# A change to a kernel

A Trainium2 kernel in Tile for eight cores. Each change is traced through the code before it is run; then its result is given, and at the end why.

## The inputs

From the reference program:

~~~python
kernel_name = 'mk_prb_d2_jaxref_r4_18b752'
~~~

The reference program's inputs, by name, type and shape, before any split over the cores:

~~~text
L0_attn_x: bfloat16 [8, 512, 256]
L0_attn_W_DKV: bfloat16 [256, 64]
L0_attn_W_UK: bfloat16 [64, 256]
L0_attn_W_UV: bfloat16 [64, 256]
L0_attn_W_UQ: bfloat16 [256, 256]
L0_attn_W_O: bfloat16 [256, 256]
L0_ffn_w1_w: bfloat16 [1024, 256]
L0_ffn_w1_s: bfloat16 [1024]
L0_ffn_w2_w: bfloat16 [1024, 256]
L0_ffn_w2_s: bfloat16 [1024]
L0_ffn_h1_w: bfloat16 [1024, 1024]
L0_ffn_h1_s: bfloat16 [1024]
L0_ffn_h2_w: bfloat16 [1024, 1024]
L0_ffn_h2_s: bfloat16 [1024]
L0_ffn_w3_w: bfloat16 [256, 1024]
L0_ffn_w3_s: bfloat16 [256]
L1_attn_Wqkv: bfloat16 [768, 256]
L1_attn_Wout: bfloat16 [256, 256]
L1_attn_Wpos: bfloat16 [16, 4]
L1_attn_coeffs: bfloat16 [4, 101]
L1_ffn_controller: bfloat16 [256, 16, 4]
L1_ffn_f1: bfloat16 [256, 16, 4, 64]
L1_ffn_f2: bfloat16 [16, 4, 64, 256]
L1_ffn_bias: bfloat16 [16, 4, 64]
~~~

## The kernel

This version passes the check below. Parts that the changes do not touch are left out, as marked.

~~~python
import numpy as np
import ml_dtypes
import concourse.bass as bass
import concourse.tile as tile
from concourse import mybir
from concourse.replica_groups import get_cc_xor_peer_info
BF = mybir.dt.bfloat16
F32 = mybir.dt.float32
I32 = mybir.dt.int32
A = mybir.ActivationFunctionType
OP = mybir.AluOpType
AX = mybir.AxisListType
_SHIFT = 20.0
_SUM_MIN = 1e-25
_SUM_MAX = 1e30
_BIAS_MAX = 15.0
_BATCH = ("core_a", "core_b", "hbm")
def input_shard_spec():
    return {"L0_attn_x": (_BATCH, None, None)}
def _const_bf16():
    c = np.zeros((128, 128 + 128 + 1024 + 32), np.float32)
    p = np.arange(128)
    c[:, 0:128] = np.eye(128)
    c[:, 128:256] = (np.arange(128)[None, :] >= p[:, None])
    u = np.abs(np.arange(1024) - 511).astype(np.float32)
    idx = np.round((u / np.float32(511)) * np.float32(127))
    idx = np.clip(idx, 0, 127)
    c[:, 256:288] = (p[:, None] // 16 == np.arange(32)[None, :])
    c[:, 288:1312] = np.maximum(idx[None, :] - p[:, None], 0) * (p[:, None] < 101)
    return c.astype(ml_dtypes.bfloat16)
def _const_f32():
    p = np.arange(128)
    c = np.zeros((128, 20), np.float32)
    c[:, 0] = (p // 16) % 2 == 0
    c[:, 1] = (p // 16) % 2 == 1
    c[:, 2:18] = np.linspace(0.0, 1e-6, 16, dtype=np.float32)[None, :]
    c[:, 18] = -0.5
    return c
def kernel(tc: tile.TileContext, ins: dict, outs: list) -> None:
    nc = tc.nc
# ... lines 41 to 43 left out
    b_scr = nc.dram_tensor("b_scr", [16, 1024], F32)
    e_scr = nc.dram_tensor("e_scr", [16, 1024], BF)
    i_scr = nc.dram_tensor("i_scr", [32, 64, 256], BF)
# ... lines 47 to 53 left out
    ):
        with tc.block(schedule_with_timeline_sim=True):
            def load2(name, d, cols, eng=nc.sync):
                t = wp.tile([128, 2, cols], BF, name=name)
                eng.dma_start(t[:], d.rearrange("(a p) c -> p a c", p=128))
                return t
            def loadT(name, d, rows_, cols):
                t = wp.tile([128, cols // 128, rows_], BF, name=name)
                nc.sync.dma_start_transpose(t[:], d)
                return t
            warm = rp.tile([128, 512], BF, name="warm", tag="P2")
            nc.vector.memset(warm[:], 0.0)
            wps = pmm.tile([128, 512], F32, name="mm", tag="mm")
            for _ in range(19):
                nc.tensor.matmul(wps[:], warm[:, 0:128], warm[:], start=True, stop=True)
            x_sb = ap.tile([128, 4, 256], BF, name="x_sb")
            nc.sync.dma_start(x_sb[:], ins["L0_attn_x"][:, :, :].rearrange("o (t p) d -> p (o t) d", p=128))
            ca = wp.tile([128, 288], BF, name="ca")
            nc.scalar.dma_start(ca[:], cb_d[:, 0:288])
            ident, causal, blk = ca[:, 0:128], ca[:, 128:256], ca[:, 256:288]
            cf = wp.tile([128, 20], F32, name="cf")
            nc.scalar.dma_start(cf[:], cf_d[:, :])
            maskE, maskO = cf[:, 0:1], cf[:, 1:2]
            wdkv = load2("wdkv", ins["L0_attn_W_DKV"][:, :], 64, nc.scalar)
            wuq = load2("wuq", ins["L0_attn_W_UQ"][:, :], 256, nc.scalar)
            wuk = wp.tile([64, 256], BF, name="wuk")
            nc.scalar.dma_start(wuk[:], ins["L0_attn_W_UK"][:, :])
            wuv = wp.tile([64, 256], BF, name="wuv")
# ... lines 82 to 84 left out
            rows = wp.tile([64, 128], BF, name="rows")
# ... lines 86 to 90 left out
            coef = wp.tile([4, 101], BF, name="coef")
            nc.gpsimd.dma_start(coef[:], ins["L1_attn_coeffs"][:, :])
            wposT = wp.tile([4, 16], BF, name="wposT")
            nc.gpsimd.dma_start(wposT[:], ins["L1_attn_Wpos"][:, :].rearrange("h f -> f h"), allow_slow_non_contiguous=True)
            w3s = wp.tile([128, 256], BF, name="w3s")
            nc.gpsimd.dma_start(w3s[:], ins["L0_ffn_w3_s"][:].partition_broadcast(128))
            h1T = loadT("h1T", ins["L0_ffn_h1_w"][:, :], 1024, 1024)
            cm = wp.tile([128, 1024], BF, name="cm")
# ... lines 99 to 105 left out
            def mmt(shape, dt=F32):
                return pmm.tile(shape, dt, name="mm", tag="mm")
            nh = ap.tile([128, 4], F32, name="nh")
            nc.gpsimd.memset(nh[:], -0.5)
            def transpose4(src, dst, flipped=None):
                for c in range(2):
                    ps = mmt([128, 512], BF)
                    for t in range(4):
                        nc.tensor.transpose(ps[:, 128 * t : 128 * t + 128], src[:, t, 128 * c : 128 * c + 128], ident)
                    nc.vector.tensor_copy(dst[:, c, :], ps[:])
                    if flipped is not None:
                        nc.vector.tensor_copy(
                            flipped[:, c, :].rearrange("p (t k) -> p t k", t=4),
                            ps[:].rearrange("p (t k) -> p t k", t=4)[:, :, ::-1],
                        )
            rec = ap.tile([128, 128], F32, name="rec")
            cnt = ap.tile([128, 2], BF, name="cnt")
            def count_safe(layer):
                r = rec[:, 64 * layer : 64 * layer + 64]
                ok = rp.tile([128, 64], F32, name="ok", tag="ok", bufs=2)
                nc.vector.tensor_scalar(ok[:], r, 1.0 / _SUM_MAX, None, OP.is_ge)
                nc.vector.scalar_tensor_tensor(
                    ok[:], r, 1.0 / _SUM_MIN, ok[:], OP.is_le, OP.mult, accum_out=cnt[:, layer : layer + 1]
                )
            def unsafe_flag():
                ps = mmt([1, 1])
                nc.tensor.matmul(ps[:], cnt[:, 0:1], ones[:], start=True, stop=False)
                nc.tensor.matmul(ps[:], b_ok[:], ones[0:16, :], start=False, stop=False)
                nc.tensor.matmul(ps[:], cnt[:, 1:2], ones[:], start=False, stop=True)
                flag = ap.tile([1, 1], I32, name="flag")
                nc.vector.tensor_scalar(flag[:], ps[:], 2 * 8192 + 16 - 0.5, None, OP.is_lt)
                return flag
            def safe_attention(qT, kE, kO, v_sb, ctx, causal_layer):
                band = wp.tile([128, 896], F32, name="band", tag="w1T")
                if causal_layer:
                    nc.gpsimd.memset(band[:, 0:384], 0.0)
                    nc.gpsimd.memset(band[:, 384:896], -1e30)
                    nc.vector.tensor_tensor(band[:, 384:512], causal, ident, OP.subtract)
                    nc.vector.tensor_scalar(band[:, 384:512], band[:, 384:512], -1e30, None, OP.mult)
                with tc.For_i(0, 4, 1) as qt:
                    qx = rp.tile([128, 2, 128], BF, name="qx", tag="t2", bufs=2)
                    nc.vector.tensor_copy(qx[:], qT[:, :, bass.ds(qt * 128, 128)])
                    for h in range(16):
                        c, r, par = h // 8, (h % 8) // 2, h % 2
                        kx = kO if par else kE
                        rows_ = slice(32 * r, 32 * r + 32)
                        if not causal_layer:
                            band = wp.tile([128, 896], F32, name="band", tag="w1T")
                            nc.sync.dma_start(band[:], bass.AP(b_scr, 1024 * h, [[1, 128], [1, 896]]))
                        sps = psc.tile([128, 2, 512], F32, name="sps", tag="sps")
                        nc.tensor.matmul(sps[:, 0, :], qx[rows_, c, :], kx[rows_, c, :], start=True, stop=True)
                        lgt = rp.tile([128, 512], F32, name="lgt", tag="th", bufs=2)
                        if causal_layer:
                            nc.vector.scalar_tensor_tensor(
                                lgt[:], sps[:, 0, :], 0.25, band[:, bass.ds(384 - qt * 128, 512)], OP.mult, OP.add
                            )
                        else:
                            for kt in range(4):
                                k_ = slice(128 * kt, 128 * kt + 128)
                                nc.vector.scalar_tensor_tensor(
                                    lgt[:, k_], sps[:, 0, k_], 0.25, band[:, bass.ds(384 - 128 * kt + qt * 128, 128)], OP.mult, OP.add
                                )
                        st = rp.tile([128, 4], F32, name="sst", tag="sst")
                        nc.vector.tensor_reduce(st[:, 0:1], lgt[:], AX.X, OP.max)
                        nc.vector.tensor_scalar(st[:, 1:2], st[:, 0:1], -1.0, None, OP.mult)
                        P = rp.tile([128, 512], BF, name="P", tag="P")
                        nc.scalar.activation(P[:], lgt[:], A.Exp, bias=st[:, 1:2], accum_out=st[:, 2:3])
                        nc.vector.reciprocal(st[:, 3:4], st[:, 2:3])
                        tps = mmt([128, 512], BF)
                        for kt in range(4):
                            nc.tensor.transpose(tps[:, 128 * kt : 128 * kt + 128], P[:, 128 * kt : 128 * kt + 128], ident)
                        PT = rp.tile([128, 512], BF, name="PT", tag="P")
                        nc.vector.tensor_copy(PT[:], tps[:])
                        ops = mmt([128, 16])
                        for kt in range(4):
                            nc.tensor.matmul(
                                ops[:], PT[:, 128 * kt : 128 * kt + 128], v_sb[:, kt, h, 0:16], start=kt == 0, stop=kt == 3
                            )
                        nc.vector.tensor_scalar(
                            ctx[:, bass.ds(qt, 1), 16 * h : 16 * h + 16].rearrange("p a d -> p (a d)"), ops[:], st[:, 3:4], None, OP.mult
                        )
            eps = wp.tile([128, 1], F32, name="eps")
            nc.gpsimd.memset(eps[:], 1e-5)
            shift = wp.tile([128, 1], F32, name="shift")
            nc.gpsimd.memset(shift[:], -_SHIFT)
            ones = wp.tile([128, 1], BF, name="ones")
            nc.gpsimd.memset(ones[:], 1.0)
            blkf = ap.tile([128, 8], F32, name="blkf")
            nc.vector.tensor_copy(blkf[:], blk[:, 0:8])
            sc = wp.tile([128, 64], F32, name="sc")
# ... lines 196 to 198 left out
            w1h = wp.tile([128, 8], F32, name="w1h")
            nc.vector.tensor_scalar(w1h[:], sc[:, 0:8], 0.5, None, OP.mult)
            s12 = wp.tile([128, 8], F32, name="s12")
            nc.vector.tensor_tensor(s12[:], w1h[:], sc[:, 8:16], OP.mult)
            h1s, h2s, ebias = sc[:, 16:24], sc[:, 24:32], sc[:, 32:64]
            xn0 = ap.tile([128, 4, 256], BF, name="xn0")
            xn0T = ap.tile([128, 2, 512], BF, name="xn0T")
            st0 = ap.tile([128, 4, 6], F32, name="st0")
            mv0 = ap.tile([128, 4, 2], F32, name="mv0")
            rs0 = ap.tile([128, 4], F32, name="rs0")
# ... lines 209 to 223 left out
            qT = ap.tile([128, 2, 512], BF, name="qT", bufs=2)
            kE = ap.tile([128, 2, 512], BF, name="kE", bufs=2)
            kO = ap.tile([128, 2, 512], BF, name="kO", bufs=2)
            v_sb = ap.tile([128, 4, 16, 17], BF, name="v_sb", bufs=2)
            nc.gpsimd.memset(v_sb[:, :, :, 16:17], 1.0)
            ckvT = ap.tile([64, 512], BF, name="ckvT")
            ps = mmt([64, 512])
# ... lines 231 to 233 left out
            def qk0(c):
                ps = mmt([128, 512])
                for a in range(2):
                    nc.tensor.matmul(ps[:], wuq[:, a, 128 * c : 128 * c + 128], xn0T[:, a, :], start=a == 0, stop=a == 1)
                nc.scalar.copy(qT[:, c, :], ps[:])
                ps = mmt([128, 512])
                nc.tensor.matmul(ps[:], wuk[:, 128 * c : 128 * c + 128], ckvT[:], start=True, stop=True)
                nc.scalar.activation(kE[:, c, :], ps[:], A.Copy, scale=maskE)
                nc.vector.tensor_scalar(kO[:, c, :], ps[:], maskO, None, OP.mult)
# ... lines 243 to 249 left out
            ctx = ap.tile([128, 4, 256], BF, name="ctx", bufs=2)
            def score(dst, qT, kx, rows_, c, kt, q0, W):
                nc.tensor.matmul(
                    dst, kx[rows_, c, 128 * kt : 128 * kt + 128], qT[rows_, c, q0 : q0 + W], start=True, stop=True
                )
            def pv(cps, P, v_sb, kt, q0, heads, g, qts, first, last):
                for n, i in enumerate(heads):
                    for qt in qts:
                        nc.tensor.matmul(
                            cps[:, qt, i, :],
                            P(n)[:, 128 * qt - q0 : 128 * qt - q0 + 128],
                            v_sb[:, kt, 4 * g + i, :],
                            start=first and n == 0 and qt == qts[0],
                            stop=last and n == len(heads) - 1 and qt == qts[-1],
                            skip_group_check=True,
                        )
            def keep_warm(bank):
                nc.tensor.matmul(bank, ident, cm[:, 0:512], start=True, stop=True)
            def scores4(qT, kE, kO, g, kt, q0, W, after=None):
                sps = psc.tile([128, 2, 2, 256], F32, name="sps", tag="sps")
                if after is not None or q0 == 256 and W == 256 and kt < 2:
                    keep_warm(sps[:, 0, :, :])
                for par, kx in enumerate((kE, kO)):
                    for j in range(2):
                        r = 64 * (g % 2) + 32 * j
                        score(sps[:, j, par, 0:W], qT, kx, slice(r, r + 32), g // 2, kt, q0, W)
                P = rp.tile([128, 2, 2, 256], BF, name="P", tag="P")
                e = nc.scalar.activation(P[:, :, :, 0:W], sps[:, :, :, 0:W], A.Exp, bias=shift[:], scale=0.25)
                if after is not None:
                    behind(e, after)
                return P, e
            def scores2(qT, kx, g, kt, q0, W, dense=True):
                sps = psc.tile([128, 2, 512], F32, name="sps", tag="sps")
                if not dense:
                    keep_warm(sps[:, 0, :])
                for j in range(2):
                    r = 64 * (g % 2) + 32 * j
                    score(sps[:, j, 0:W], qT, kx, slice(r, r + 32), g // 2, kt, q0, W)
                P = rp.tile([128, 2, 512], BF, name="P", tag="P")
                e = nc.scalar.activation(P[:, :, 0:W], sps[:, :, 0:W], A.Exp, bias=shift[:], scale=0.25)
                return P, e
            def behind(ins, other):
                tc.add_manual_dep(
                    ins.ins,
                    other.ins.name,
                    mybir.DependencyInfo(mybir.DependencyClass.NoSync, mybir.DependencyReason.DATA),
                    reason="order on the engine",
                )
            def finish_group(cps, g, rec, ctx):
                rg = rec[:, 16 * g : 16 * g + 16].rearrange("p (t r) -> p t r", t=4)
                nc.vector.reciprocal(rg, cps[:, :, :, 16])
                nc.vector.tensor_tensor(
                    ctx[:, :, 64 * g : 64 * g + 64].rearrange("p t (r d) -> p t r d", r=4),
                    cps[:, :, :, 0:16],
                    rg.unsqueeze(3).to_broadcast([128, 4, 4, 16]),
                    OP.mult,
                )
            state = {}
            def l0_front(g, kt):
                W = 512 - 128 * kt
# ... lines 310 to 324 left out
            def l0_back(g, kt, parts):
                if kt == 0:
                    state["cps"] = pctx.tile([128, 4, 4, 17], F32, name="cps", tag="cps")
                for n, (P, heads) in enumerate(parts):
                    pv(state["cps"], P, v_sb, kt, 128 * kt, heads, g, range(kt, 4), kt == 0 and n == 0, kt == 3)
                if kt == 3:
                    finish_group(state["cps"], g, rec[:, 0:64], ctx)
            hT = ap.tile([128, 8, 512], BF, name="hT")
            u1 = ap.tile([128, 8, 512], BF, name="u1")
            g1 = u1
            g2 = ap.tile([128, 8, 512], BF, name="g2", tag="hT")
            def ffn_in(m):
                if m % 2:
                    pair = psc.tile([128, 2, 512], F32, name="sps", tag="sps")
# ... lines 339 to 344 left out
                th = rp.tile([128, 512], F32, name="th", tag="th", bufs=2)
                nc.scalar.activation(th[:], pa, A.Tanh, scale=w1h[:, m : m + 1])
                t2 = rp.tile([128, 512], F32, name="t2", tag="t2", bufs=2)
                nc.vector.scalar_tensor_tensor(t2[:], th[:], 1.0, pa, OP.add, OP.mult)
                nc.vector.scalar_tensor_tensor(hT[:, m, :], pb, s12[:, m : m + 1], t2[:], OP.mult, OP.mult)
            def ffn_h1(m):
                ps = mmt([128, 512])
                for a in range(8):
                    nc.tensor.matmul(ps[:], h1T[:, a, 128 * m : 128 * m + 128], hT[:, a, :], start=a == 0, stop=a == 7)
                nc.vector.tensor_scalar(u1[:, m, :], ps[:], h1s[:, m : m + 1], None, OP.mult)
            b_ok = wp.tile([16, 1], BF, name="b_ok")
            E = wp.tile([128, 16, 896], BF, name="E")
            At = wp.tile([101, 16], BF, name="At")
            e_sb = ap.tile([16, 1024], BF, name="e_sb", tag="xn1F")
            def bias_rows(i):
                psb = mmt([16, 512])
                nc.tensor.matmul(psb[:], At[:], cm[0:101, 512 * i : 512 * i + 512], start=True, stop=True)
                return psb
            def position_bias():
                psA = mmt([101, 16])
                nc.tensor.matmul(psA[:], coef[:], wposT[:], start=True, stop=True)
                nc.vector.tensor_scalar(At[:], psA[:], 1.0 / 127.0, None, OP.mult)
                for i in range(2):
                    nc.scalar.activation(e_sb[:, 512 * i : 512 * i + 512], bias_rows(i)[:], A.Exp)
                nc.sync.dma_start(e_scr[:, :], e_sb[:])
                nc.sync.dma_start(E[:], bass.AP(e_scr, 0, [[1, 128], [1024, 16], [1, 896]]))
            def check_bias():
                lim = wp.tile([16, 3], F32, name="lim")
                nc.vector.tensor_reduce(lim[:, 0:1], e_sb[:], AX.X, OP.max)
                nc.vector.tensor_reduce(lim[:, 1:2], e_sb[:], AX.X, OP.min)
                nc.vector.tensor_scalar(lim[:, 2:3], lim[:, 0:1], float(np.exp(_BIAS_MAX)), None, OP.is_le)
                nc.vector.scalar_tensor_tensor(
                    b_ok[:], lim[:, 1:2], float(np.exp(-_BIAS_MAX)), lim[:, 2:3], OP.is_ge, OP.mult
                )
            def store_bias():
                b_sb = ap.tile([16, 1024], F32, name="b_sb", tag="x1")
                for i in range(2):
                    nc.vector.tensor_copy(b_sb[:, 512 * i : 512 * i + 512], bias_rows(i)[:])
                nc.sync.dma_start(b_scr[:, :], b_sb[:])
            def load_f1():
                return load2("f1", ins["L1_ffn_f1"][:, :, :, :].rearrange("d e s f -> d (e s f)"), 4096)
            f1_fast = load_f1()
            f2 = wp.tile([128, 32, 256], BF, name="f2")
# ... lines 388 to 390 left out
            w3x = w3T
            nc.gpsimd.tensor_tensor(w3x[:], w3T[:], w3s[:].unsqueeze(1).to_broadcast([128, 8, 256]), OP.mult)
            quads = [(g, kt) for g in range(4) for kt in range(4)]
            parts = {}
# ... lines 395 to 412 left out
            for m in range(4):
                gelu = nc.scalar.activation(g1[:, 2 * m : 2 * m + 2, :], u1[:, 2 * m : 2 * m + 2, :], A.Gelu)
                behind(gelu, state["exp"])
            count_safe(0)
            check_bias()
            def turn_ctx(ctx):
                ctxT = ap.tile([128, 2, 512], BF, name="ctxT")
                transpose4(ctx, ctxT)
                return ctxT
            def ffn_h2(hf, ms):
                cols = slice(256 * hf, 256 * hf + 256)
                for m in ms:
                    ps = mmt([128, 256])
                    for a in range(8):
                        nc.tensor.matmul(ps[:], h2T[:, a, 128 * m : 128 * m + 128], g1[:, a, cols], start=a == 0, stop=a == 7)
                    state["gelu"] = nc.scalar.activation(g2[:, m, cols], ps[:], A.Gelu, scale=h2s[:, m : m + 1])
            class Layer1:
                def __init__(self, ctxT, f1):
                    self.ctxT, self.f1 = ctxT, f1
                    self.x1 = ap.tile([128, 4, 256], F32, name="x1")
                    self.xn1 = ap.tile([128, 4, 256], BF, name="xn1")
                    self.xn1T = ap.tile([128, 2, 512], BF, name="xn1T", tag="xn0T")
                    self.xn1F = ap.tile([128, 2, 512], BF, name="xn1F", tag="xn1F")
                    self.st = ap.tile([128, 4, 6], F32, name="st1")
                    self.mv = ap.tile([128, 4, 2], F32, name="mv1")
                    self.rs = ap.tile([128, 4], F32, name="rs1")
                    self.qT = ap.tile([128, 2, 512], BF, name="qT", bufs=2)
                    self.kE = ap.tile([128, 2, 512], BF, name="kE", bufs=2)
                    self.kO = ap.tile([128, 2, 512], BF, name="kO", bufs=2)
                    self.v = ap.tile([128, 4, 16, 17], BF, name="v_sb", bufs=2)
                    nc.gpsimd.memset(self.v[:, :, :, 16:17], 1.0)
                    self.ctx = ap.tile([128, 4, 256], BF, name="ctx", bufs=2)
                    self.lg = ap.tile([64, 32, 16], F32, name="lg")
                    self.mx = ap.tile([64, 32], F32, name="mx")
                    self.perm = ap.tile([64, 512], BF, name="perm")
                    self.permT = ap.tile([128, 4, 64], BF, name="permT")
                    self.R = wp.tile([128, 4, 8, 64], BF, name="R", tag="w1T")
                    self.S = wp.tile([128, 4, 4, 128], BF, name="S", tag="w2T")
                    self.selT = None
                def norm(self, hf):
                    x1, xn1, st, mv, rs = self.x1, self.xn1, self.st, self.mv, self.rs
                    pr = psc.tile([128, 2, 512], F32, name="sps", tag="sps")
# ... lines 455 to 470 left out
                def turn(self, hf):
                    for i in range(2):
                        t = 2 * hf + i
                        ts_ = slice(128 * t, 128 * t + 128)
                        tp = mmt([128, 2, 128], BF)
                        for c in range(2):
                            nc.tensor.transpose(tp[:, c, :], self.xn1[:, t, 128 * c : 128 * c + 128], ident)
                        nc.scalar.copy(self.xn1T[:, :, ts_], tp[:])
                        nc.vector.tensor_copy(self.xn1F[:, :, ts_], tp[:, :, ::-1])
                def qkv(self, hf):
                    cols = slice(256 * hf, 256 * hf + 256)
                    for c in range(2):
                        ps = mmt([128, 2, 256])
                        for which in (1, 0):
                            o = 256 * which + 128 * c
                            for a in range(2):
                                nc.tensor.matmul(
                                    ps[:, which, :], wqkvT[:, a, o : o + 128], self.xn1T[:, a, cols], start=a == 0, stop=a == 1
                                )
                        back = ps[:, 1, :].rearrange("p (t k) -> p t k", t=2)[:, :, ::-1]
                        nc.scalar.activation(
                            self.kE[:, c, cols].rearrange("p (t k) -> p t k", t=2), back, A.Copy, scale=maskE
                        )
                        nc.vector.tensor_scalar(
                            self.kO[:, c, cols].rearrange("p (t k) -> p t k", t=2), back, maskO, None, OP.mult
                        )
                        nc.scalar.copy(self.qT[:, c, cols], ps[:, 0, :])
                    ps = mmt([128, 2, 256])
                    for i in range(2):
                        t = 2 * hf + i
                        for a in range(2):
                            nc.tensor.matmul(
                                ps[:, i, :], self.xn1F[:, a, 128 * t : 128 * t + 128], wqkvT[:, a, 512:768], start=a == 0, stop=a == 1
                            )
                    nc.vector.tensor_copy(
                        self.v[:, 2 * hf : 2 * hf + 2, :, 0:16], ps[:].rearrange("p t (h d) -> p t h d", h=16)
                    )
                def choose(self, hf):
                    gs = slice(16 * hf, 16 * hf + 16)
                    lg, mx, perm, permT, R, S = self.lg, self.mx, self.perm, self.permT, self.R, self.S
                    ps = mmt([64, 256])
                    for a in range(2):
                        nc.tensor.matmul(
                            ps[:], ctrl[:, a, :], self.xn1T[:, a, 256 * hf : 256 * hf + 256], start=a == 0, stop=a == 1
                        )
                    nc.vector.tensor_tensor(
                        lg[:, gs, :],
                        ps[:].rearrange("e (g t) -> e g t", t=16),
                        cf[0:64, 2:18].unsqueeze(1).to_broadcast([64, 16, 16]),
                        OP.add,
                    )
                    nc.vector.tensor_reduce(mx[:, gs], lg[:, gs, :], AX.X, OP.max)
                    nc.vector.tensor_tensor(
                        perm[:, 256 * hf : 256 * hf + 256].rearrange("e (g t) -> e g t", t=16),
                        lg[:, gs, :],
                        mx[:, gs].unsqueeze(2).to_broadcast([64, 16, 16]),
                        OP.is_equal,
                    )
                    t2_ = slice(2 * hf, 2 * hf + 2)
                    psP = mmt([128, 2, 64], BF)
                    for i in range(2):
                        t = 2 * hf + i
                        nc.tensor.transpose(psP[:, i, :], perm[:, 128 * t : 128 * t + 128], ident[0:64, 0:64])
                    nc.vector.tensor_copy(permT[:, t2_, :], psP[:])
                    for g in range(8):
                        op = nc.gpsimd.tensor_scalar(
                            R[:, t2_, g, :], permT[:, t2_, :], blkf[:, g : g + 1], 0.0, OP.mult, OP.add
                        )
                    return op
                def gather(self, hf):
                    if self.selT is None:
                        self.selT = ap.tile([128, 2, 64, 32], BF, name="selT", tag="u1")
                    for t in (2 * hf, 2 * hf + 1):
                        for c in range(2):
                            ps = mmt([128, 8, 64])
                            nc.tensor.matmul(
                                ps[:], self.xn1[:, t, 128 * c : 128 * c + 128], self.R[:, t, :, :], start=True, stop=True
                            )
                            nc.vector.tensor_copy(
                                self.selT[:, c, :, 8 * t : 8 * t + 8], ps[:].rearrange("p g e -> p e g")
                            )
                    for t in (2 * hf, 2 * hf + 1):
                        ps = mmt([128, 4, 128], BF)
                        for q in range(4):
                            nc.tensor.transpose(
                                ps[:, q, :], self.R[:, t, 2 * q : 2 * q + 2, :].rearrange("p g e -> p (g e)"), ident
                            )
                        nc.vector.tensor_copy(self.S[:, t, :, :], ps[:])
                def experts_in(self, b):
                    if b == 0:
                        self.innerT = ap.tile([128, 32, 32], BF, name="innerT")
                    if b >= 0:
                        ps = mmt([128, 16, 32])
                        for pr in range(16):
                            for half in range(2):
                                es = 2 * (16 * b + pr) + half
                                for a in range(2):
                                    nc.tensor.matmul(
                                        ps[64 * half : 64 * half + 64, pr, :],
                                        self.f1[:, a, 64 * es : 64 * es + 64],
                                        self.selT[:, a, es, :],
                                        start=a == 0,
                                        stop=a == 1,
                                    )
                        tmp = rp.tile([128, 16, 32], BF, name="itmp", tag="itmp", bufs=2)
                        nc.vector.tensor_tensor(
                            tmp[:], ps[:], ebias[:, 16 * b : 16 * b + 16].unsqueeze(2).to_broadcast([128, 16, 32]), OP.add
                        )
                        nc.vector.tensor_scalar(self.innerT[:, 16 * b : 16 * b + 16, :], tmp[:], 0.0, None, OP.max)
                def experts_out(self, cp):
                    if cp == 0:
                        self.inter = ap.tile([128, 8, 2, 256], BF, name="inter", tag="u1")
# ... lines 583 to 604 left out
                    self.inter2 = wp.tile([128, 16, 256], BF, name="inter2", tag="f1")
# ... lines 606 to 608 left out
                def scatter(self, h):
                    if h == 0:
                        self.ctxT = ap.tile([128, 2, 512], BF, name="ctxT")
# ... lines 612 to 636 left out
                def result(self):
                    for t in range(2):
                        nc.vector.tensor_tensor(
                            res[:, 2 * t : 2 * t + 2, :], self.fin[t][:], self.x1[:, 2 * t : 2 * t + 2, :], OP.add
                        )
                def early(self, g, kt, after):
                    P, _ = scores4(self.qT, self.kE, self.kO, g, kt, 0, 256, after)
                    off = 384 - 128 * kt
                    nc.vector.tensor_tensor(
                        paa[:, g, kt, :, :],
                        P[:].rearrange("p j k q -> p (j k) q"),
                        E[:, 4 * g : 4 * g + 4, off : off + 256],
                        OP.mult,
                    )
                def front(self, g, kt):
                    if kt < 2:
                        P, _ = scores4(self.qT, self.kE, self.kO, g, kt, 256, 256)
                        Pm = rp.tile([128, 4, 256], BF, name="P2", tag="P2")
                        off = 640 - 128 * kt
                        nc.vector.tensor_tensor(
                            Pm[:], P[:].rearrange("p j k q -> p (j k) q"), E[:, 4 * g : 4 * g + 4, off : off + 256], OP.mult
                        )
                        return [(lambda n: Pm[:, n, :], range(4))]
                    out_ = []
                    for par, kx in enumerate((self.kE, self.kO)):
                        P, _ = scores2(self.qT, kx, g, kt, 0, 512, False)
                        Pm = rp.tile([128, 2, 512], BF, name="P2", tag="P2")
                        off = 384 - 128 * kt
                        h0 = 4 * g + par
                        eng = nc.gpsimd if par == 0 and g < 3 else nc.vector
                        eng.tensor_tensor(Pm[:], P[:], E[:, h0 : h0 + 3 : 2, off : off + 512], OP.mult)
                        out_.append((lambda n, Pm=Pm: Pm[:, n, :], (par, 2 + par)))
                    return out_
                def back(self, g, kt, parts):
                    if kt == 0:
                        self.cps = pctx.tile([128, 4, 4, 17], F32, name="cps", tag="cps")
                        for k in range(2):
                            pv(self.cps, lambda n: paa[:, g, k, n, :], self.v, k, 0, range(4), g, range(2), k == 0, False)
                    for P, heads in parts:
                        if kt < 2:
                            pv(self.cps, P, self.v, kt, 256, heads, g, range(2, 4), False, False)
                        else:
                            pv(self.cps, P, self.v, kt, 0, heads, g, range(4), False, kt == 3)
                    if kt == 3:
                        finish_group(self.cps, g, rec[:, 64:128], self.ctx)
            res = ap.tile([128, 4, 256], BF, name="res", tag="xn0")
            paa = wp.tile([128, 4, 2, 4, 256], BF, name="paa", tag="h1T")
# ... lines 684 to 729 left out
            every = wp.tile([128, 4, 8, 256], BF, name="every", tag="h2T")
# ... lines 731 to 734 left out
        with tc.If(unsafe > 0, preferred_fallthrough_block=False):
            ctx_s = ap.tile([128, 4, 256], BF, name="ctx", bufs=2)
            safe_attention(qT, kE, kO, v_sb, ctx_s, True)
            store_bias()
            again = Layer1(turn_ctx(ctx_s), load_f1())
            for hf in range(2):
# ... lines 741 to 743 left out
                again.choose(hf)
                again.gather(hf)
            safe_attention(again.qT, again.kE, again.kO, again.v, again.ctx, False)
            for b in range(2):
# ... lines 748 to 783 left out
~~~

## The check

Each version is built for the chip and then run in the instruction-level simulator with its race detector on. The run must end, and the outputs must be finite and agree with the reference within bounds. A version can fail by a data race, a semaphore race, a deadlock, NaN or inf, wrong values, a read of memory that it has not written, or a refusal by the build. The simulator fills memory that was never written with NaN and refuses most reads of bytes that still belong to an earlier tile. Tile gives a tile its slot at its first write; tiles of one tag take their slots in the order in which the code first writes them, while other ready work may be reordered; a deadlock over slots is found when the kernel is built. The race detector takes semaphore waits and drains, with what follows from them, as order. Queue order serves between TensorE's matmuls and transposes, except in the row-tile case below; on another engine it does not order a compute instruction's write after an earlier compute instruction's read, whatever the distance. It also counts as data races, when nothing orders them, two engines on one PSUM bank and 32-partition quadrant, reads included; two matmuls from different row tiles of one tiling mode into one bank and quadrant; and two Pool instructions in which different Q7 cores both read or both write the same 16 partitions, the cores being counted from each operand's start partition. A wait on an engine's compute instruction covers its earlier compute instructions. Most reads of SBUF or PSUM bytes last written under another tensor's name are refused, padding included.

## Change 1, to the kernel above

~~~diff
--- before.py
+++ after.py
@@ -13,7 +13,7 @@
 _SHIFT = 20.0
 _SUM_MIN = 1e-25
 _SUM_MAX = 1e30
-_BIAS_MAX = 15.0
+_BIAS_MAX = 4.0
 _BATCH = ("core_a", "core_b", "hbm")
 def input_shard_spec():
     return {"L0_attn_x": (_BATCH, None, None)}
@@ -30,11 +30,14 @@
     return c.astype(ml_dtypes.bfloat16)
 def _const_f32():
     p = np.arange(128)
-    c = np.zeros((128, 20), np.float32)
+    c = np.zeros((128, 24), np.float32)
     c[:, 0] = (p // 16) % 2 == 0
     c[:, 1] = (p // 16) % 2 == 1
     c[:, 2:18] = np.linspace(0.0, 1e-6, 16, dtype=np.float32)[None, :]
-    c[:, 18] = -0.5
+    for m in range(4):
+        c[:, 18 + m] = (p // 16) % 4 == m
+    c[:, 22] = p % 2 == 0
+    c[:, 23] = 4.0 * (p % 2 == 1)
     return c
 def kernel(tc: tile.TileContext, ins: dict, outs: list) -> None:
     nc = tc.nc
@@ -61,7 +64,7 @@
                 t = wp.tile([128, cols // 128, rows_], BF, name=name)
                 nc.sync.dma_start_transpose(t[:], d)
                 return t
-            warm = rp.tile([128, 512], BF, name="warm", tag="P2")
+            warm = rp.tile([128, 512], BF, name="warm", tag="P", bufs=8)
             nc.vector.memset(warm[:], 0.0)
             wps = pmm.tile([128, 512], F32, name="mm", tag="mm")
             for _ in range(19):
@@ -71,7 +74,7 @@
             ca = wp.tile([128, 288], BF, name="ca")
             nc.scalar.dma_start(ca[:], cb_d[:, 0:288])
             ident, causal, blk = ca[:, 0:128], ca[:, 128:256], ca[:, 256:288]
-            cf = wp.tile([128, 20], F32, name="cf")
+            cf = wp.tile([128, 24], F32, name="cf")
             nc.scalar.dma_start(cf[:], cf_d[:, :])
             maskE, maskO = cf[:, 0:1], cf[:, 1:2]
             wdkv = load2("wdkv", ins["L0_attn_W_DKV"][:, :], 64, nc.scalar)
@@ -135,7 +138,7 @@
                 flag = ap.tile([1, 1], I32, name="flag")
                 nc.vector.tensor_scalar(flag[:], ps[:], 2 * 8192 + 16 - 0.5, None, OP.is_lt)
                 return flag
-            def safe_attention(qT, kE, kO, v_sb, ctx, causal_layer):
+            def safe_attention(qT, keys, v_sb, ctx, causal_layer):
                 band = wp.tile([128, 896], F32, name="band", tag="w1T")
                 if causal_layer:
                     nc.gpsimd.memset(band[:, 0:384], 0.0)
@@ -146,14 +149,13 @@
                     qx = rp.tile([128, 2, 128], BF, name="qx", tag="t2", bufs=2)
                     nc.vector.tensor_copy(qx[:], qT[:, :, bass.ds(qt * 128, 128)])
                     for h in range(16):
-                        c, r, par = h // 8, (h % 8) // 2, h % 2
-                        kx = kO if par else kE
-                        rows_ = slice(32 * r, 32 * r + 32)
+                        c = h // 8
+                        rows_, kx = keys(h)
                         if not causal_layer:
                             band = wp.tile([128, 896], F32, name="band", tag="w1T")
                             nc.sync.dma_start(band[:], bass.AP(b_scr, 1024 * h, [[1, 128], [1, 896]]))
                         sps = psc.tile([128, 2, 512], F32, name="sps", tag="sps")
-                        nc.tensor.matmul(sps[:, 0, :], qx[rows_, c, :], kx[rows_, c, :], start=True, stop=True)
+                        nc.tensor.matmul(sps[:, 0, :], qx[rows_, c, :], kx, start=True, stop=True)
                         lgt = rp.tile([128, 512], F32, name="lgt", tag="th", bufs=2)
                         if causal_layer:
                             nc.vector.scalar_tensor_tensor(
@@ -168,13 +170,13 @@
                         st = rp.tile([128, 4], F32, name="sst", tag="sst")
                         nc.vector.tensor_reduce(st[:, 0:1], lgt[:], AX.X, OP.max)
                         nc.vector.tensor_scalar(st[:, 1:2], st[:, 0:1], -1.0, None, OP.mult)
-                        P = rp.tile([128, 512], BF, name="P", tag="P")
+                        P = rp.tile([128, 512], BF, name="P", tag="P", bufs=8)
                         nc.scalar.activation(P[:], lgt[:], A.Exp, bias=st[:, 1:2], accum_out=st[:, 2:3])
                         nc.vector.reciprocal(st[:, 3:4], st[:, 2:3])
                         tps = mmt([128, 512], BF)
                         for kt in range(4):
                             nc.tensor.transpose(tps[:, 128 * kt : 128 * kt + 128], P[:, 128 * kt : 128 * kt + 128], ident)
-                        PT = rp.tile([128, 512], BF, name="PT", tag="P")
+                        PT = rp.tile([128, 512], BF, name="PT", tag="P", bufs=8)
                         nc.vector.tensor_copy(PT[:], tps[:])
                         ops = mmt([128, 16])
                         for kt in range(4):
@@ -222,8 +224,8 @@
                 cp = nc.scalar.copy if i else nc.vector.tensor_copy
                 cp(xn0T[:, :, 256 * i : 256 * i + 256], tp[:])
             qT = ap.tile([128, 2, 512], BF, name="qT", bufs=2)
-            kE = ap.tile([128, 2, 512], BF, name="kE", bufs=2)
-            kO = ap.tile([128, 2, 512], BF, name="kO", bufs=2)
+            kE = ap.tile([128, 2, 512], BF, name="kE")
+            kO = ap.tile([128, 2, 512], BF, name="kO")
             v_sb = ap.tile([128, 4, 16, 17], BF, name="v_sb", bufs=2)
             nc.gpsimd.memset(v_sb[:, :, :, 16:17], 1.0)
             ckvT = ap.tile([64, 512], BF, name="ckvT")
@@ -252,6 +254,9 @@
                 nc.tensor.matmul(
                     dst, kx[rows_, c, 128 * kt : 128 * kt + 128], qT[rows_, c, q0 : q0 + W], start=True, stop=True
                 )
+            def keys0(h):
+                r = 32 * (h % 8 // 2)
+                return slice(r, r + 32), (kO if h % 2 else kE)[r : r + 32, h // 8, :]
             def pv(cps, P, v_sb, kt, q0, heads, g, qts, first, last):
                 for n, i in enumerate(heads):
                     for qt in qts:
@@ -263,29 +268,21 @@
                             stop=last and n == len(heads) - 1 and qt == qts[-1],
                             skip_group_check=True,
                         )
-            def keep_warm(bank):
-                nc.tensor.matmul(bank, ident, cm[:, 0:512], start=True, stop=True)
-            def scores4(qT, kE, kO, g, kt, q0, W, after=None):
+            def scores4(qT, kE, kO, g, kt, q0, W):
                 sps = psc.tile([128, 2, 2, 256], F32, name="sps", tag="sps")
-                if after is not None or q0 == 256 and W == 256 and kt < 2:
-                    keep_warm(sps[:, 0, :, :])
                 for par, kx in enumerate((kE, kO)):
                     for j in range(2):
                         r = 64 * (g % 2) + 32 * j
                         score(sps[:, j, par, 0:W], qT, kx, slice(r, r + 32), g // 2, kt, q0, W)
-                P = rp.tile([128, 2, 2, 256], BF, name="P", tag="P")
+                P = rp.tile([128, 2, 2, 256], BF, name="P", tag="P", bufs=8)
                 e = nc.scalar.activation(P[:, :, :, 0:W], sps[:, :, :, 0:W], A.Exp, bias=shift[:], scale=0.25)
-                if after is not None:
-                    behind(e, after)
                 return P, e
-            def scores2(qT, kx, g, kt, q0, W, dense=True):
+            def scores2(qT, kx, g, kt, q0, W):
                 sps = psc.tile([128, 2, 512], F32, name="sps", tag="sps")
-                if not dense:
-                    keep_warm(sps[:, 0, :])
                 for j in range(2):
                     r = 64 * (g % 2) + 32 * j
                     score(sps[:, j, 0:W], qT, kx, slice(r, r + 32), g // 2, kt, q0, W)
-                P = rp.tile([128, 2, 512], BF, name="P", tag="P")
+                P = rp.tile([128, 2, 512], BF, name="P", tag="P", bufs=8)
                 e = nc.scalar.activation(P[:, :, 0:W], sps[:, :, 0:W], A.Exp, bias=shift[:], scale=0.25)
                 return P, e
             def behind(ins, other):
@@ -364,18 +361,19 @@
                 psA = mmt([101, 16])
                 nc.tensor.matmul(psA[:], coef[:], wposT[:], start=True, stop=True)
                 nc.vector.tensor_scalar(At[:], psA[:], 1.0 / 127.0, None, OP.mult)
+                lim = wp.tile([16, 2], F32, name="lim")
                 for i in range(2):
-                    nc.scalar.activation(e_sb[:, 512 * i : 512 * i + 512], bias_rows(i)[:], A.Exp)
+                    ps = bias_rows(i)
+                    e_ = e_sb[:, 512 * i : 512 * i + 512]
+                    nc.vector.tensor_reduce(lim[:, i : i + 1], ps[:], AX.X, OP.max, apply_absolute_value=True)
+                    tb = rp.tile([16, 512], BF, name="tb", tag="tb", bufs=2)
+                    nc.scalar.activation(e_, ps[:], A.Exp)
+                    nc.vector.tensor_scalar(tb[:], ps[:], cf[0:16, 23:24], None, OP.mult)
+                    nc.vector.scalar_tensor_tensor(e_, e_, cf[0:16, 22:23], tb[:], OP.mult, OP.add)
+                nc.vector.tensor_scalar(lim[:, 1:2], lim[:, 1:2], _BIAS_MAX, None, OP.is_le)
+                nc.vector.scalar_tensor_tensor(b_ok[:], lim[:, 0:1], _BIAS_MAX, lim[:, 1:2], OP.is_le, OP.mult)
                 nc.sync.dma_start(e_scr[:, :], e_sb[:])
                 nc.sync.dma_start(E[:], bass.AP(e_scr, 0, [[1, 128], [1024, 16], [1, 896]]))
-            def check_bias():
-                lim = wp.tile([16, 3], F32, name="lim")
-                nc.vector.tensor_reduce(lim[:, 0:1], e_sb[:], AX.X, OP.max)
-                nc.vector.tensor_reduce(lim[:, 1:2], e_sb[:], AX.X, OP.min)
-                nc.vector.tensor_scalar(lim[:, 2:3], lim[:, 0:1], float(np.exp(_BIAS_MAX)), None, OP.is_le)
-                nc.vector.scalar_tensor_tensor(
-                    b_ok[:], lim[:, 1:2], float(np.exp(-_BIAS_MAX)), lim[:, 2:3], OP.is_ge, OP.mult
-                )
             def store_bias():
                 b_sb = ap.tile([16, 1024], F32, name="b_sb", tag="x1")
                 for i in range(2):
@@ -414,7 +412,6 @@
                 gelu = nc.scalar.activation(g1[:, 2 * m : 2 * m + 2, :], u1[:, 2 * m : 2 * m + 2, :], A.Gelu)
                 behind(gelu, state["exp"])
             count_safe(0)
-            check_bias()
             def turn_ctx(ctx):
                 ctxT = ap.tile([128, 2, 512], BF, name="ctxT")
                 transpose4(ctx, ctxT)
@@ -437,8 +434,7 @@
                     self.mv = ap.tile([128, 4, 2], F32, name="mv1")
                     self.rs = ap.tile([128, 4], F32, name="rs1")
                     self.qT = ap.tile([128, 2, 512], BF, name="qT", bufs=2)
-                    self.kE = ap.tile([128, 2, 512], BF, name="kE", bufs=2)
-                    self.kO = ap.tile([128, 2, 512], BF, name="kO", bufs=2)
+                    self.kM = ap.tile([128, 4, 2, 512], BF, name="kM")
                     self.v = ap.tile([128, 4, 16, 17], BF, name="v_sb", bufs=2)
                     nc.gpsimd.memset(self.v[:, :, :, 16:17], 1.0)
                     self.ctx = ap.tile([128, 4, 256], BF, name="ctx", bufs=2)
@@ -477,6 +473,9 @@
                             nc.tensor.transpose(tp[:, c, :], self.xn1[:, t, 128 * c : 128 * c + 128], ident)
                         nc.scalar.copy(self.xn1T[:, :, ts_], tp[:])
                         nc.vector.tensor_copy(self.xn1F[:, :, ts_], tp[:, :, ::-1])
+                def keys(self, h):
+                    r = 64 * (h % 4 // 2)
+                    return slice(r, r + 64), self.kM[r : r + 64, 2 * (h % 8 // 4) + h % 2, h // 8, :]
                 def qkv(self, hf):
                     cols = slice(256 * hf, 256 * hf + 256)
                     for c in range(2):
@@ -485,15 +484,18 @@
                             o = 256 * which + 128 * c
                             for a in range(2):
                                 nc.tensor.matmul(
-                                    ps[:, which, :], wqkvT[:, a, o : o + 128], self.xn1T[:, a, cols], start=a == 0, stop=a == 1
+                                    ps[:, which, :],
+                                    wqkvT[:, a, o : o + 128].rearrange("p (m j x) -> p j m x", m=2, j=2),
+                                    self.xn1T[:, a, cols],
+                                    start=a == 0,
+                                    stop=a == 1,
                                 )
-                        back = ps[:, 1, :].rearrange("p (t k) -> p t k", t=2)[:, :, ::-1]
-                        nc.scalar.activation(
-                            self.kE[:, c, cols].rearrange("p (t k) -> p t k", t=2), back, A.Copy, scale=maskE
-                        )
-                        nc.vector.tensor_scalar(
-                            self.kO[:, c, cols].rearrange("p (t k) -> p t k", t=2), back, maskO, None, OP.mult
-                        )
+                        kT = rp.tile([128, 256], BF, name="kT", tag="kT", bufs=2)
+                        nc.vector.tensor_copy(
+                            kT[:].rearrange("p (t k) -> p t k", t=2), ps[:, 1, :].rearrange("p (t k) -> p t k", t=2)[:, :, ::-1]
+                        )
+                        for m in range(4):
+                            nc.vector.tensor_scalar(self.kM[:, m, c, cols], kT[:], cf[:, 18 + m : 19 + m], None, OP.mult)
                         nc.scalar.copy(self.qT[:, c, cols], ps[:, 0, :])
                     ps = mmt([128, 2, 256])
                     for i in range(2):
@@ -639,33 +641,50 @@
                         nc.vector.tensor_tensor(
                             res[:, 2 * t : 2 * t + 2, :], self.fin[t][:], self.x1[:, 2 * t : 2 * t + 2, :], OP.add
                         )
+                def scored(self, dst, g, kt, q0, W, pars, after=None):
+                    sps = psc.tile([128, 2, len(pars), W], F32, name="sps", tag="sps")
+                    off = 384 - 128 * kt + q0
+                    for n, par in enumerate(pars):
+                        for j in range(2):
+                            rows_, kx = self.keys(4 * g + 2 * j + par)
+                            nc.tensor.matmul(
+                                sps[:, j, n, :],
+                                kx[:, 128 * kt : 128 * kt + 128],
+                                self.qT[rows_, g // 2, q0 : q0 + W],
+                                start=n == 0,
+                                stop=par == 0,
+                                skip_group_check=True,
+                            )
+                    if 1 in pars:
+                        for j in range(2):
+                            nc.tensor.matmul(
+                                sps[:, j, 0, :],
+                                ident,
+                                E[:, 4 * g + 2 * j + 1, off : off + W],
+                                start=False,
+                                stop=True,
+                                skip_group_check=True,
+                            )
+                    e = nc.scalar.activation(dst, sps[:, :, ::-1, :], A.Exp, bias=shift[:], scale=0.25)
+                    if after is not None:
+                        behind(e, after)
+                    if 0 in pars:
+                        d0 = dst[:, :, 0, :]
+                        nc.vector.tensor_tensor(d0, d0, E[:, 4 * g : 4 * g + 3 : 2, off : off + W], OP.mult)
                 def early(self, g, kt, after):
-                    P, _ = scores4(self.qT, self.kE, self.kO, g, kt, 0, 256, after)
-                    off = 384 - 128 * kt
-                    nc.vector.tensor_tensor(
-                        paa[:, g, kt, :, :],
-                        P[:].rearrange("p j k q -> p (j k) q"),
-                        E[:, 4 * g : 4 * g + 4, off : off + 256],
-                        OP.mult,
+                    self.scored(
+                        paa[:, g, kt, :, :].rearrange("p (j a) q -> p j a q", j=2), g, kt, 0, 256, (1, 0), after
                     )
                 def front(self, g, kt):
                     if kt < 2:
-                        P, _ = scores4(self.qT, self.kE, self.kO, g, kt, 256, 256)
-                        Pm = rp.tile([128, 4, 256], BF, name="P2", tag="P2")
-                        off = 640 - 128 * kt
-                        nc.vector.tensor_tensor(
-                            Pm[:], P[:].rearrange("p j k q -> p (j k) q"), E[:, 4 * g : 4 * g + 4, off : off + 256], OP.mult
-                        )
-                        return [(lambda n: Pm[:, n, :], range(4))]
+                        P = rp.tile([128, 2, 2, 256], BF, name="P", tag="P", bufs=8)
+                        self.scored(P[:], g, kt, 256, 256, (1, 0))
+                        return [(lambda n: P[:, n // 2, n % 2, :], range(4))]
                     out_ = []
-                    for par, kx in enumerate((self.kE, self.kO)):
-                        P, _ = scores2(self.qT, kx, g, kt, 0, 512, False)
-                        Pm = rp.tile([128, 2, 512], BF, name="P2", tag="P2")
-                        off = 384 - 128 * kt
-                        h0 = 4 * g + par
-                        eng = nc.gpsimd if par == 0 and g < 3 else nc.vector
-                        eng.tensor_tensor(Pm[:], P[:], E[:, h0 : h0 + 3 : 2, off : off + 512], OP.mult)
-                        out_.append((lambda n, Pm=Pm: Pm[:, n, :], (par, 2 + par)))
+                    for par in (0, 1):
+                        P = rp.tile([128, 2, 1, 512], BF, name="P", tag="P", bufs=8)
+                        self.scored(P[:], g, kt, 0, 512, (par,))
+                        out_.append((lambda n, P=P: P[:, n, 0, :], (par, 2 + par)))
                     return out_
                 def back(self, g, kt, parts):
                     if kt == 0:
@@ -734,7 +753,7 @@
         unsafe = nc.values_load(flag[0:1, 0:1], min_val=0, max_val=1)
         with tc.If(unsafe > 0, preferred_fallthrough_block=False):
             ctx_s = ap.tile([128, 4, 256], BF, name="ctx", bufs=2)
-            safe_attention(qT, kE, kO, v_sb, ctx_s, True)
+            safe_attention(qT, keys0, v_sb, ctx_s, True)
             store_bias()
             again = Layer1(turn_ctx(ctx_s), load_f1())
             for hf in range(2):
@@ -743,7 +762,7 @@
                 again.qkv(hf)
                 again.choose(hf)
                 again.gather(hf)
-            safe_attention(again.qT, again.kE, again.kO, again.v, again.ctx, False)
+            safe_attention(again.qT, again.keys, again.v, again.ctx, False)
             for b in range(2):
                 again.experts_in(b)
             for cp in range(4):
~~~

### Trace

1. The diff, in order.
   - `_BIAS_MAX` goes from 15 to 4. `cf` grows to 24 columns: four 16-row masks at 18..21, an even-row flag at 22, and 4.0 on odd rows at 23.
   - `warm` moves from tag `P2` to `P`, and every printed `P` gets `bufs=8`.
   - `safe_attention` takes a function `keys`; `keys0` serves layer 0.
   - `kE` and `kO` lose `bufs=2`. `Layer1` gets `kM` [128,4,2,512].
   - `keep_warm` and the `after` and `dense` arguments of `scores4` and `scores2` go.
   - `position_bias` makes a mixed `e_sb` and computes `b_ok`, with new tag `tb`; `check_bias` goes.
   - `qkv` permutes weight columns and fills `kM` through new tag `kT`.
   - `scored` replaces the layer-1 scores, adding bias by matmul for odd heads and by a multiply for even heads.
   - `early` and `front` call `scored`; the Pool multiply goes.

2. Are permuted columns and masks consistent? The view `"p (m j x) -> p j m x"` with m=2, j=2 gives x=32, so weight column 64m+32j+x lands on output partition 64j+32m+x. Head h has m=h%8//4, j=h%4//2 and x=16·(h%2)+d. `keys` takes `r = 64 * (h % 4 // 2)` and mask 2m+h%2. The mask is `(p // 16) % 4 == m`; on partition 64j+32m+16par+d, p//16 modulo 4 is 2m+par. Head 0 gives rows 0..15, mask 0. Head 7 gives j=1, m=1, par=1: rows 112..127, r=64, mask 3. Head 13 gives c=1, j=0, m=1, par=1: rows 48..63, mask 3. All agree. The query goes through the same permuted view, so the 64-row product keeps only the wanted head. V uses columns 512:768, unpermuted.

3. Is the permuted stationary operand legal? It is partition dim 0 plus steps 32, 64, 1 with counts 2, 2, 32: three free dims and 128 columns. The Trainium skill gives an operand four dims of step and count, with partitions from dim 0 alone, which this satisfies. How the builder compares its shape with the output is not printed; the element count 128 matches the output partitions.

4. Do different row tiles of `scored` meet in one PSUM bank? The tile is `[128, 2, len(pars), W]` F32. For (1,0) with W=256 the j step is 2·256·4 = 2048 bytes; for one par with W=512 it is 1·512·4 = 2048. So j=0 fills one bank and j=1 the next. For h=4g+2j+par, `r` is 64j. Rows 0..63 therefore write only bank 0 and rows 64..127 only bank 1. The `ident` matmul uses all 128 rows, another tiling mode, and follows in TensorE's queue. The row-tile clause concerns one tiling mode, so no pair meets it.

5. Does a start flag destroy an unfinished sum? For pars (1,0), the order in bank j is: par 1 with `start=n == 0` True on columns 0..255; par 0 with start False on columns 256..511; `ident` with start False on columns 0..255. The first clears the written-bits over the bank and sets those of its columns. The second finds clear bits and overwrites. The third finds set bits and adds, which is the idiom the Trainium skill's PSUM page allows for disjoint columns. For (0,) there is a single start-and-stop matmul; for (1,) a start followed by the `ident` add. `skip_group_check=True` is on all of them. No stale data remains.

6. Does the exponential reach the right heads? `sps[:, :, ::-1, :]` puts par 0 in dst index 0 and par 1 in index 1. `paa` is viewed as (j a), so n=2j+par, as `pv` with `range(4)` expects. In `front`, `P[:, n // 2, n % 2, :]` matches. For kt≥2 index n is j and heads are `(par, 2 + par)`; `P=P` binds each tile. Offsets: early 384−128kt; front with q0=256 gives 640−128kt; kt=3 gives 0, reading 0..511 of 896.

7. Is the bias value right? Row h of `e_sb` becomes exp(b) times column 22 plus b times column 23: exp(b) for even h, 4b for odd h. In `scored`, exp(0.25·(qk+4b)−20) is the wanted value for odd heads. Even heads get `d0` times E from heads 4g and 4g+2, both even; odd ones use 4g+2j+1. Rounding of 4b at |b|≤4 moves b by at most about 0.008, and a larger |b| clears `b_ok` and takes the safe path, where `store_bias` recomputes plain rows. That path reads `b_scr`, not E.

8. `position_bias` ordering: `lim[:, i]` takes the absolute maximum of half i. Column 1 then becomes a 0/1 flag, and `b_ok` multiplies it by column 0 ≤ 4. Both columns are written first. The PSUM tile has Vector, Scalar, then Vector readers in one bank; Tile tracks the pairs and inserts the semaphores. `e_` is written by Scalar, then updated in place by Vector at equal addresses, before the DMA that reads it. `b_ok` keeps its name and is written before `unsafe_flag`, since E's load comes from the same function.

9. Are there slots that cannot be freed? `warm` is the first user of tag `P`, released after 19 matmuls. A layer-1 `front` writes one `P` for kt<2 and two otherwise, freed by `back`; it formerly wrote the same number of `P2`, while also consuming `P`. `early` now writes `paa` directly. The pool's old depth is in lines left out; the explicit eight covers four two-tile quads. The second `Layer1` reuses `kM`, whose first readers precede the If. `kE` and `kO` now have one writer each, and `keys0` still reads them in the If with nothing replacing them.

10. Space per partition: `kM` adds 8 KiB, the spare `kE` and `kO` give back up to 4 KiB, `kT` takes 1 KiB and `tb` 2 KiB. Eight `P` slots take 16 KiB against the former `P` plus `P2`. The pool depths lie in the left-out lines, so no total can be formed; growth looks like some 7 KiB if the `P` trade is even.

11. Left-over reads: column 18 of `cf` was −0.5 and is now a mask. Printed code uses `nh` for −0.5; norm is partly left out. `kM` is written on all four masks, both c and both halves before full use. The in-place `tensor_tensor` has both inputs starting at partition 0, so no quadrant mismatch arises. Layer 0's calls to `scores4` and `scores2` sit in l0_front, partly left out, whose lines the diff does not alter.

12. Weighing: no certain fault emerges. The riskiest new access is the `ident` accumulate into a bank shared with the par-0 scores; it is closed by `start=n == 0` with disjoint columns and one bank per j. The remaining doubts are SBUF space and the multi-dim stationary view. The forecast is a pass.

Verdict before the run: it passes the check (chance of passing: 76 in 100).

### Result

The version was refused by the build.

~~~text
AssertionError: matmul: the stationary operand (lhsT) lowers to [[1536, 128], [32, 2], [64, 2], [1, 32]], which must be a [K, M] pattern with exactly one free dimension (got 4 dims including the partition dim); slice or rearrange lhsT so its free dims merge (the compiler back end: "RHS AP can only have one free dimension")
~~~

## Trying a fix

Step 3 asked whether the stationary view is legal and left its shape rule open. The refused pattern is that view: in `[[1536, 128], [32, 2], [64, 2], [1, 32]]`, 1536 is the row of `wqkvT`, 32 and 64 are the steps of j and m, and `lhsT` may keep one free dimension.

~~~diff
--- before.py
+++ after.py
@@ -483,12 +483,14 @@
                         for which in (1, 0):
                             o = 256 * which + 128 * c
-                            for a in range(2):
-                                nc.tensor.matmul(
-                                    ps[:, which, :],
-                                    wqkvT[:, a, o : o + 128].rearrange("p (m j x) -> p j m x", m=2, j=2),
-                                    self.xn1T[:, a, cols],
-                                    start=a == 0,
-                                    stop=a == 1,
-                                )
+                            for b in range(4):
+                                w = o + 64 * (b % 2) + 32 * (b // 2)
+                                for a in range(2):
+                                    nc.tensor.matmul(
+                                        ps[32 * b : 32 * b + 32, which, :],
+                                        wqkvT[:, a, w : w + 32],
+                                        self.xn1T[:, a, cols],
+                                        start=a == 0,
+                                        stop=a == 1,
+                                    )
                         kT = rp.tile([128, 256], BF, name="kT", tag="kT", bufs=2)
                         nc.vector.tensor_copy(
~~~

Each stationary operand is now 32 contiguous columns. Block b starts at source column 64·(b%2)+32·(b//2) and fills partitions 32b to 32b+31, so j=b//2 and m=b%2 as `keys` expects. Every sum closes before its quadrant's next start flag, and no memory is added. The new risk is a column tile at partition 96; the SBUF total, hidden so far, and the full-height `ident` add after 64-row tiles also stay open. A pass is a little likelier than not. Chance of passing: 58 in 100.

The patched version was refused by the build.

~~~text
ValueError: Not enough space for pool "rot" with 29.625 kb per partition, max_allocated=0 in MemoryType.SB. There was 28.375 kb per partition left
Pool allocated at kernel.py:53
~~~

### A second try, on top of the first

The run shows the first fault gone: no stationary operand is refused, and a fault that it hid now shows. The pool "rot" wants 29.625 kb per partition and 28.375 kb is left, 1.25 kb short. The printed `rp` tags give that total: `P` 8·2 = 16, `t2` and `th` 4 each, `ok` 0.5, `itmp` 2, `tb` 2 and `kT` 1 make 29.5; `sst`, at a likely four padded 32-byte slots, adds 0.125. `tb` and `kT` came with the change, and `kM` took more from the other pool. A repair must free at least 1.25 kb. `tb` is 1 kb per slot, and `itmp`, first written in `experts_in`, has two slots of the same size. Sharing that tag frees 2 kb.

~~~diff
--- before.py
+++ after.py
@@ -367,5 +367,5 @@
                     e_ = e_sb[:, 512 * i : 512 * i + 512]
                     nc.vector.tensor_reduce(lim[:, i : i + 1], ps[:], AX.X, OP.max, apply_absolute_value=True)
-                    tb = rp.tile([16, 512], BF, name="tb", tag="tb", bufs=2)
+                    tb = rp.tile([16, 512], BF, name="tb", tag="itmp", bufs=2)
                     nc.scalar.activation(e_, ps[:], A.Exp)
                     nc.vector.tensor_scalar(tb[:], ps[:], cf[0:16, 23:24], None, OP.mult)
~~~

The pool falls from 29.625 to 27.625 kb, within 28.375. Both `tb` tiles have their last read inside `position_bias`, which reads nothing that `experts_in` writes, so `experts_in` likely finds the two slots free and writes `tmp` whole before reading it; no circle of slots arises. Still untested is the column tile at partition 96 in `qkv`, whose build got past the first message. This keeps the forecast moderate. Chance of passing: 67 in 100.

The patched version passed the check.

The run confirms both patches together, on the simulator and not on a chip. Column tiles up to partition 96 and the full-height `ident` add pass, and "rot" fits. The patch cures both refusals and keeps the permuted rows, masks and eight `P` slots. It gives up 128-column matmuls, as one `qkv` call issues 32 for query and key instead of 8, and separate slots for `tb` and `tmp`. The tag sharing was not run alone; the row of `wqkvT` rests on left-out lines. The call of `position_bias` and the first calls of `experts_in` lie in left-out lines too, so that the two slots are free by then is read from the passing run and not from printed calls.

## Why change 1 failed

Two rules decide the case. The first comes from the build's message: a stationary operand may have one free dimension only, narrower than the four pairs of step and count that the Trainium skill's SBUF page gives an operand. The m step would have to be 32 to merge with x, and the j step would then have to be 64 to merge with both; here they are 64 and 32. Before the change the slice of `wqkvT` was unpermuted and contiguous.

The second is that each pool's slots must fit in what the earlier pools leave. Before the change, `P` and `P2` at a likely four slots each took the same 16 kb that eight `P` slots take, and neither `tb`, `kT` nor `kM` existed.

On a chip. The build refuses this version, so no program exists and nothing reaches a chip.

The trace in hindsight. Step 3 went wrong. It listed "three free dims and 128 columns" correctly, then wrote "which this satisfies", which is true of the general operand layout, but it took that layout as the limit for a stationary operand.

Printed code gave a hint: the other stationary operands are plain slices or have free dims that merge, as in `self.R[:, t, 2 * q : 2 * q + 2, :].rearrange("p g e -> p (g e)")`.

Step 12 did keep "the multi-dim stationary view" and SBUF space as doubts but weighed both below a pass, and both were faults. Step 10 counted the new tiles and left the total open for want of pool depths. Step 2's mapping holds, and the patched version keeps it.

To carry over. When a change gives a matmul's stationary operand a new view, through a `rearrange` or a slice, write out its step and count pairs and check that all free dims merge into one; the general operand layout does not settle what lhsT accepts. When it also adds tiles, treat growth with an unknown total as a real risk, and look for a tag in the same pool whose slots are large enough and whose tiles are not in use at the same time.
